# A change to a kernel

A Trainium2 kernel in Tile. Each change is traced through the code before it is run; then its result is given, and at the end why.

## The inputs

From the reference program:

~~~python
kernel_name = 'mk_conv_preact_d2_conv_nchw32_5b27bc'
~~~

The reference program's inputs, by name, type and shape:

~~~text
x: float32 [8, 32, 128, 128]
L0_conv_dct_w: float32 [256, 8, 1, 1]
L0_conv_w1: float32 [256, 256, 1, 1]
L0_conv_w2: float32 [256, 1, 3, 3]
L0_conv_w3: float32 [256, 256, 1, 1]
L0_conv_w4: float32 [256, 1, 3, 3]
L0_conv_w5: float32 [256, 256, 1, 1]
L0_conv_w6: float32 [256, 1, 3, 3]
L0_conv_inv_dct_w: float32 [256, 8, 1, 1]
L0_conv_agg_w: float32 [32, 256, 1, 1]
L1_conv_kernel: float32 [5, 5]
~~~

## The kernel

This version passes the check below. Parts that the changes do not touch are left out, as marked.

~~~python
from collections import deque
from contextlib import ExitStack
import concourse.bass as bass
import concourse.tile as tile
from concourse import mybir
from concourse._compat import with_exitstack
F32 = mybir.dt.float32
BF16 = mybir.dt.bfloat16
U32 = mybir.dt.uint32
AF = mybir.ActivationFunctionType
ALU = mybir.AluOpType
ORDERED = {mybir.EngineType.PE, mybir.EngineType.DVE, mybir.EngineType.Activation}
P = 128
C, K, H, W = 32, 8, 128, 128
CK = C * K
NO = 25
R = 8
NS = H // R
TW = 12
NT = 11
QW = TW + 4
HR = 38
HX = W + 4
SR = 6
EPS = 1e-5
C_ID = 2
C_B = 132
C_G = C_B + 152
C_G2 = C_G + 128
C_M32 = C_G2 + 32
C_M16 = C_M32 + 32
C_Q = C_M16 + 16
C_BASE = C_Q + 1
C_N = C_BASE + 4
# ... lines 35 to 51 left out
):
    nc = tc.nc
    NB = x.shape[0]
    const = ctx.enter_context(tc.tile_pool(name="const", bufs=1))
    keep = ctx.enter_context(tc.tile_pool(name="keep", bufs=1))
    xnp = ctx.enter_context(tc.tile_pool(name="xn", bufs=1))
    work = ctx.enter_context(tc.tile_pool(name="work", bufs=2))
    dram = ctx.enter_context(
        tc.tile_pool(name="dram", bufs=2, space=bass.MemoryType.DRAM)
    )
    ps_x = ctx.enter_context(
        tc.tile_pool(name="ps_x", bufs=5, space=bass.MemoryType.PSUM)
    )
    ps_d = ctx.enter_context(
        tc.tile_pool(name="ps_d", bufs=1, space=bass.MemoryType.PSUM)
    )
    def load_image(b, *engines):
        xn = xnp.tile([P, HR, HX], F32, name=f"xn_{b}", tag="xn")
        for rg in range(4):
            engine = engines[rg % len(engines)]
            s = slice(C * rg, C * (rg + 1))
            lo = 32 * rg - 3
            a, z = max(lo, 0), min(lo + HR, H)
            engine.dma_start(xn[s, a - lo : z - lo, 2 : 2 + W], x[b, :, a:z, :])
            for r in range(HR):
                y = lo + r
                if y < 0 or y >= H:
                    y = min(max(y, 0), H - 1)
                    engine.dma_start(
                        xn[s, r : r + 1, 2 : 2 + W], x[b, :, y : y + 1, :]
                    )
        return xn
    first = load_image(0, nc.scalar, nc.sync)
    cst = const.tile([P, C_N], F32, name="cst")
    nc.sync.dma_start(cst, consts)
    ident = cst[:, C_ID : C_ID + P]
    lw1 = const.tile([P, 2, CK], F32, name="lw1")
    lw3 = const.tile([P, 2, CK], F32, name="lw3")
    lw5 = const.tile([P, 2, CK], F32, name="lw5")
    ldct = const.tile([P, 2, 64], F32, name="ldct")
    lagg = const.tile([P, 2, C], F32, name="lagg")
    dwd = const.tile([P, 3, 2, 4, 3, C], F32, name="dwd")
    tb = [const.tile([P, 4, 4, W], F32, name=f"t{i}") for i in range(3)]
    tv = [const.tile([P, R + 2, W + 2], F32, name=f"tv{i}") for i in range(3)]
    for t in tv:
        nc.gpsimd.memset(t, 0.0)
    dwv = const.tile([P, 3, 9], F32, name="dwv")
    for n, w in enumerate((w2, w4, w6)):
        nc.sync.dma_start(dwv[:, n], w[P:CK].rearrange("p o a b -> p (o a b)"))
    band = const.tile([P, 5, P], F32, name="band")
    kb = const.tile([P, 25], F32, name="kb")
    ones = const.tile([C, P], F32, name="ones")
    nc.gpsimd.memset(ones, 1.0)
    neg = const.tile([P, 60], F32, name="neg")
    nc.vector.memset(neg, 0.0)
    nc.vector.tensor_copy(neg[:, 28:32], cst[:, C_B + 24 : C_B + 24 + P : 32])
    nplace = const.tile([P, 1], F32, name="nplace")
    nc.vector.tensor_scalar(nplace, cst[:, C_Q : C_Q + 1], -1.0, None, op0=ALU.mult)
    inner = const.tile([P, 2], F32, name="inner")
    for i in range(2):
        nc.vector.tensor_reduce(
            inner[:, i : i + 1],
            cst[:, C_M32 + 3 * i : C_M32 + C : 4],
            axis=mybir.AxisListType.X,
            op=ALU.add,
        )
    nc.vector.tensor_scalar(inner, inner, -1.0, 1.0, op0=ALU.mult, op1=ALU.add)
    with tc.tile_pool(name="setup", bufs=1) as sp:
        dwt = sp.tile([P, 3, 4, 9], F32, name="dwt")
        for n, w in enumerate((w2, w4, w6)):
# ... lines 122 to 127 left out
            for u in range(2):
                for dy in range(3):
                    s = slice(C * (u + dy), C * (u + dy + 1))
                    nc.gpsimd.tensor_tensor(
                        dwd[s, n, u],
                        cst[s, C_M32 : C_M32 + C]
                        .unsqueeze(1)
                        .unsqueeze(1)
                        .to_broadcast([C, 4, 3, C]),
                        dwt[s, n, :, 3 * dy : 3 * dy + 3].unsqueeze(3).to_broadcast([C, 4, 3, C]),
                        ALU.mult,
                    )
    xbp = ctx.enter_context(tc.tile_pool(name="xb", bufs=2))
    accp = ctx.enter_context(tc.tile_pool(name="acc", bufs=1))
    ps_dw = ctx.enter_context(
        tc.tile_pool(name="ps_dw", bufs=1, space=bass.MemoryType.PSUM)
    )
    dsum = keep.tile([P, R + 2, W + 2], F32, name="dsum")
    nc.gpsimd.memset(dsum, 0.0)
    held = set()
    xtd, xbd, idxd, x1d, stats = {}, {}, {}, {}, {}
    queues = {"D": deque(), "A": deque(), "P": deque(), "Q": deque()}
    PAIR = 1.95
    pairs = [0]
    now = [0]
    def push(task):
        want = next(task, None)
        if want:
            which, cost, *wait = want
            queues[which].append((cost, task, now[0] + (wait[0] if wait else 0)))
    def run(which, credit=1e9):
        q, took = queues[which], 0.0
        for _ in range(len(q) if which != "D" else 1000):
            i = next(
                (
                    i
                    for i, (c, _, at) in enumerate(q)
                    if at <= now[0] and (c != PAIR or pairs[0] < 2)
                ),
                None,
            )
            if i is None or took >= credit:
                break
            cost, task, _ = q[i]
            del q[i]
            took += cost
            pairs[0] += cost == PAIR
            push(task)
        if which == "Q":
            pairs[0] = 0
        return took
    def inverse_std(dst, var, tmp):
        nc.vector.tensor_scalar(tmp, var, EPS, None, op0=ALU.add)
        yield "A", 0
        nc.scalar.activation(tmp, tmp, AF.Sqrt)
        yield "D", 0.1
        nc.vector.reciprocal(dst, tmp)
    def group_stats(mv, name):
        lhsT = cst[:, C_G : C_G + P]
        mr = work.tile([P, 2], F32, name=f"mr_{name}", tag="mr")
        tmp = work.tile([P, 2], F32, name=f"tmp_{name}", tag="stmp")
        yield "P", 0
        pm = ps_x.tile([P, 512], F32, name=f"pm_{name}", tag="x")
# ... lines 191 to 198 left out
        pv = ps_x.tile([P, 512], F32, name=f"pv_{name}", tag="x")
# ... lines 200 to 204 left out
    def weights():
        natural, kc = {}, None
        for i, (name, w) in enumerate((("w1", w1), ("w3", w3), ("w5", w5))):
            t = accp.tile([P, 2, R * W // 2], F32, name=f"nat_{name}", tag=f"acc{i + 1}0")
# ... lines 209 to 212 left out
        kc = accp.tile([P, 2, R * W // 2], F32, name="w1_kc", tag="acc31")
# ... lines 214 to 219 left out
        for name, dst in (("w1", lw1), ("w3", lw3), ("w5", lw5)):
            for g in range(2):
                yield "P", 0
                ps = ps_x.tile([P, 512], F32, name=f"ps_{name}_{g}", tag="x")
# ... lines 224 to 230 left out
    def mixes():
        dq = work.tile([P, 2, K], F32, name="dq", tag="dq", bufs=1)
# ... lines 233 to 238 left out
        m8 = work.tile([P, 8], F32, name="m8", tag="m16", bufs=1)
        yield "D", 1.0, 10
        nc.vector.tensor_reduce(
            m8,
            cst[:, C_M32 : C_M32 + C].rearrange("p (a c) -> p c a", c=8),
            axis=mybir.AxisListType.X,
            op=ALU.add,
        )
        for m in range(2):
            nc.vector.tensor_tensor(
                ldct[:, m].rearrange("p (c i) -> p c i", i=K),
                m8.unsqueeze(2).to_broadcast([P, 8, K]),
                dq[:, m].unsqueeze(1).to_broadcast([P, 8, K]),
                ALU.mult,
            )
        iv = work.tile([P, 2, K], F32, name="iv", tag="iv", bufs=1)
        nc.sync.dma_start(iv, inv_w.rearrange("(m p) k a b -> p m (k a b)", p=P))
        ag = work.tile([C, CK], F32, name="ag", tag="xr")
        nc.sync.dma_start(ag, agg_w.rearrange("c i a b -> c (i a b)"))
        for m in range(2):
            yield "D", 0.5
            ib = work.tile([P, P], F32, name=f"ib_{m}", tag="xm")
            nc.vector.tensor_tensor(
                ib.rearrange("p (c k) -> p c k", k=K),
                cst[:, C_M16 : C_M16 + 16].unsqueeze(2).to_broadcast([P, 16, K]),
                iv[:, m].unsqueeze(1).to_broadcast([P, 16, K]),
                ALU.mult,
            )
            yield "P", 0
            ps = ps_x.tile([P, 512], F32, name=f"ps_ag_{m}", tag="x")[:, :C]
            nc.tensor.transpose(ps, ag[:, m * P : (m + 1) * P], ident[:C, :C])
            agt = work.tile([P, C], F32, name=f"agt_{m}", tag="agt")
            nc.scalar.copy(agt, ps)
            yield "P", 0
            ps2 = ps_x.tile([P, 512], F32, name=f"ps_ia_{m}", tag="x")[:, :C]
            nc.tensor.matmul(ps2, ib, agt, start=True, stop=True)
            nc.scalar.copy(lagg[:, m], ps2)
    def bands():
        nc.sync.dma_start(kb, k5.rearrange("a b -> (a b)").partition_broadcast(P))
        for dx in range(5):
            yield "D", 1.8
            nc.vector.tensor_scalar(
                band[:, dx], cst[:, 0:P], kb[:, dx : dx + 1], None, op0=ALU.mult
            )
            for i in range(1, 5):
                nc.vector.scalar_tensor_tensor(
                    band[:, dx],
                    cst[:, i : i + P],
                    kb[:, 5 * i + dx : 5 * i + dx + 1],
                    band[:, dx],
                    op0=ALU.mult,
                    op1=ALU.add,
                )
    def prep(b):
        xn = load_image(b, nc.gpsimd) if b else first
        yield "P", 0
        yield "D", 5.5
        st = work.tile([P, 8, 6], F32, name=f"st_{b}", tag="st")
        for i in range(8):
            nc.vector.bn_stats(
                st[:, i], xn[:, 3 + 4 * i : 7 + 4 * i, 2 : 2 + W]
            )
        mv = work.tile([P, 2], F32, name=f"mv_{b}", tag="mv")
        nc.vector.bn_aggr(mv, st.rearrange("p a b -> p (a b)"))
        yield "A", 0
        nc.scalar.copy(xn[:, :, 0:2], xn[:, :, 2:3].to_broadcast([P, HR, 2]))
        nc.scalar.copy(
            xn[:, :, 2 + W :], xn[:, :, 1 + W : 2 + W].to_broadcast([P, HR, 2])
        )
        mr = yield from group_stats(mv, f"a{b}")
        nc.vector.tensor_scalar(
            xn, xn, mr[:, 0:1], mr[:, 1:2], op0=ALU.subtract, op1=ALU.mult
        )
        push(sources(b, xn))
        idx = work.tile([P, 4, 8, K, 4], U32, name=f"idx_{b}", tag="idx", bufs=1)
        sq = dram.tile([NO // 2, 4, HR - 2, HX], F32, name=f"sq_{b}", tag="sq")
        for i in range((HR - 2) // SR):
            pd = ps_d.tile([P, SR // 2, HX], F32, name=f"pd_{b}_{i}", tag="pd")
            for aa in ((2, 4), (0, 0), (1, 1), (3, 2), (4, 3), (5, 5)):
                yield "D", PAIR
                push(squares(b, i, pd, xn, aa, sq, idx))
    def sources(b, xn):
        xl = dram.tile([H, W, C], F32, name=f"xl_{b}", tag="xl")
        for r in range(0, 32, 4):
            yield "P", 0
            pt = ps_x.tile([P, 4, P], F32, name=f"px_{b}_{r}", tag="x")
            for q in range(4):
                nc.tensor.transpose(pt[:, q], xn[:, 3 + r + q, 2 : 2 + W], ident)
            xs = work.tile([P, 4, P], F32, name=f"xs_{b}_{r}", tag="ct")
            nc.scalar.copy(xs, pt)
            for q in range(4):
                nc.gpsimd.dma_start(
                    xl.rearrange("(g r) x c -> r x g c", g=4)[r + q],
                    xs[:, q].rearrange("p (g c) -> p g c", c=C),
                )
        xt = xtd[b] = dram.tile([H, QW, NT, C], F32, name=f"xtd_{b}", tag="xtd")
        for j in range(QW):
            ta, tz = (1 if j < 2 else 0), (NT if j < 10 else NT - 1)
            xa = TW * ta + j - 2
            nc.gpsimd.dma_start(
                xt[:, j, ta:tz], xl[:, xa : xa + TW * (tz - ta - 1) + 1 : TW]
            )
        for ja, jz, t, at in ((0, 2, 0, 0), (10, QW, NT - 1, W - 1)):
            nc.gpsimd.dma_start(
                xt[:, ja:jz, t], xl[:, at : at + 1].to_broadcast([H, jz - ja, C])
            )
    def squares(b, i, pd, xn, aa, sq, idx):
        r0 = SR * i
        ds = []
        for e in range(2):
            o = 13 + 2 * aa[e] + e
            dy, dx = o // 5 - 2, o % 5 - 2
            ca, cz = max(0, -dx), min(HX, HX - dx)
            df = work.tile([P, SR, HX], F32, name=f"df_{b}_{i}_{o}", tag="df", bufs=4)
            nc.vector.tensor_sub(
                df[:, :, ca:cz],
                xn[:, r0 : r0 + SR, ca:cz],
                xn[:, r0 + dy : r0 + dy + SR, ca + dx : cz + dx],
            )
            ds.append((df, ca, cz))
        yield "A", 0
        for df, ca, cz in ds:
            nc.scalar.activation(df[:, :, ca:cz], df[:, :, ca:cz], AF.Square)
        yield "Q", 0
        for e in range(2):
            for h in range(2):
                df, ca, cz = ds[e]
                j = 2 * e + h
                nc.tensor.matmul(
                    pd[C * j : C * (j + 1), :, ca:cz],
                    neg[:, 28 - 4 * aa[e] : 60 - 4 * aa[e]],
                    df[:, SR // 2 * h : SR // 2 * (h + 1), ca:cz],
                    start=aa[0] == 2,
                    stop=aa[0] == 5,
                    skip_group_check=True,
                )
        if aa[0] < 5:
            return
        sm = work.tile([P, SR // 2, HX], F32, name=f"sm_{b}_{i}", tag="sm", bufs=1)
        nc.scalar.copy(sm, pd)
        for e in range(2):
            for h in range(2):
                j = 2 * e + h
                nc.gpsimd.dma_start(
                    sq[e::2, :, r0 + SR // 2 * h : r0 + SR // 2 * (h + 1)].rearrange(
                        "o g r x -> o g (r x)"
                    ),
                    sm[C * j : C * j + 24].rearrange("p r x -> p (r x)"),
                )
        q = {1: 0, 3: 1, 4: 2, 5: 3}.get(i)
        if q is not None:
            push(costs(b, q, sq, idx))
    def costs(b, i, sq, idx):
        yield "A", 0, 2
        while held:
            yield "A", 0, 1
        held.add(b)
        nc.gpsimd.dma_start(
            dsum[52:100, :, 1 : 1 + W],
# ... lines 398 to 407 left out
        v = work.tile([P, R, W + 2], F32, name=f"v_{b}_{i}", tag="v", bufs=1)
# ... lines 409 to 411 left out
        if i == 0:
            nc.vector.scalar_tensor_tensor(
                v[:, 0], dsum[:, 0], inner[:, 0:1], dsum[:, 1], op0=ALU.mult, op1=ALU.add
            )
        r1 = R - 1 if i == 3 else R
        nc.vector.tensor_add(v[:, :r1], v[:, :r1], dsum[:, 2 : 2 + r1])
        if i == 3:
            nc.vector.scalar_tensor_tensor(
                v[:, r1], dsum[:, R + 1], inner[:, 1:2], v[:, r1], op0=ALU.mult, op1=ALU.add
            )
        nc.vector.tensor_add(cost, v[:, :, 0:W], v[:, :, 1 : 1 + W])
        nc.vector.tensor_add(cost, cost, v[:, :, 2 : 2 + W])
        for h in range(0, R, 4):
            yield "P", 0
            pt = ps_x.tile([P, 4, P], F32, name=f"pt_{b}_{i}_{h}", tag="x")
            for q in range(4):
                nc.tensor.transpose(pt[:, q], cost[:, h + q], ident)
            if h:
                held.clear()
            ct = work.tile([P, 4, P], F32, name=f"ct_{b}_{i}_{h}", tag="ct")
            nc.scalar.copy(ct[:, :, 0 : 4 * NO], pt[:, :, 0 : 4 * NO])
            mx = work.tile([P, 16, K], F32, name=f"mx_{b}_{i}_{h}", tag="mx")
            for q in range(4):
                yield "D", 1.85
                y = 8 * i + h + q
                for rg in range(4):
                    c25 = ct[:, q, rg : rg + 4 * NO - 3 : 4]
                    nc.vector.max(mx[:, 4 * q + rg], c25)
                    nc.vector.max_index(
                        idx[:, rg, y // 4, :, y % 4], mx[:, 4 * q + rg], c25
                    )
        push(places(b, idx, i))
    def places(b, idx, i):
        if i == 0:
            idxd[b] = dram.tile([4, 8, K * 4, W], BF16, name=f"idxd_{b}", tag="idxd")
        yield "D", 2.6
        oc = work.tile([P, R, W + 2], F32, name=f"oc_{b}_{i}", tag="v", bufs=1)
        oc = oc.rearrange("p r w -> p (r w)")
        o, ct = oc[:, 0:256], oc[:, 256:512]
        nc.vector.tensor_copy(
            o.rearrange("p (g z) -> p g z", g=4),
            idx[:, :, 2 * i : 2 * i + 2].rearrange("p g s k y -> p g (s k y)"),
        )
        nc.vector.tensor_scalar(ct, o, 5.0, None, op0=ALU.is_ge)
        for lim in (10.0, 15.0, 20.0):
            nc.vector.scalar_tensor_tensor(ct, o, lim, ct, op0=ALU.is_ge, op1=ALU.add)
        nc.vector.scalar_tensor_tensor(o, ct, float(QW - 5), o, op0=ALU.mult, op1=ALU.add)
        o3 = o.rearrange("p (s y) -> p s y", y=4)
        nc.vector.tensor_tensor(
            o3,
            o3,
            cst[:, C_BASE : C_BASE + 4].unsqueeze(1).to_broadcast([P, 64, 4]),
            ALU.add,
        )
        yield "P", 0
        for h in range(2):
            pt = ps_x.tile([P, 512], F32, name=f"pi_{b}_{i}_{h}", tag="x")
            nc.tensor.transpose(pt[:, :P], o[:, h * P : (h + 1) * P], ident)
            li = work.tile([P, P], BF16, name=f"li_{b}_{i}_{h}", tag="li")
            nc.scalar.copy(li, pt[:, :P])
            nc.gpsimd.dma_start(
                idxd[b][2 * h : 2 * h + 2, 2 * i : 2 * i + 2].rearrange("g s k x -> g (s k) x"),
                li,
            )
        ready.add((b, i))
        if i == 3:
            ready.add(b)
    ready = set()
    xbs, xts, ibs, selss = {}, {}, {}, {}
    def gather_load(b, s4, g):
        if g == 0:
            xt = xts[b, s4] = work.tile([P, NT, C], F32, name=f"xt_{b}_{s4}", tag="xt", bufs=3)
            ys = [min(max(4 * s4 - 2 + r, 0), H - 1) for r in range(8)]
            if ys[7] - ys[0] == 7:
                nc.gpsimd.dma_start(
                    xt.rearrange("p t c -> p (t c)"),
                    xtd[b][ys[0] : ys[0] + 8].rearrange("r x t c -> (r x) (t c)"),
                )
            else:
                for r, y in enumerate(ys):
                    nc.gpsimd.dma_start(
                        xt[QW * r : QW * (r + 1)].rearrange("p t c -> p (t c)"),
                        xtd[b][y].rearrange("x t c -> x (t c)"),
                    )
        for k2 in range(2):
            ib = work.tile(
                [P, 2, 4, W], BF16, name=f"ib_{b}_{s4}_{g}_{k2}", tag="ib", bufs=5
            )
            k0 = 4 * g + 2 * k2
            nc.gpsimd.dma_start(
                ib.rearrange("p k y x -> p (k y x)"),
                idxd[b][s4 // 8, s4 % 8, 4 * k0 : 4 * k0 + 8]
                .rearrange("k x -> (k x)")
                .partition_broadcast(P),
            )
            ibs[b, s4, g, k2] = ib
    def gather_select(b, s4, g, k2=(0, 1)):
        for k2 in k2:
            sel = work.tile(
                [P, 2, 4, W], F32, name=f"sel_{b}_{s4}_{g}_{k2}", tag="sel", bufs=4
            )
            ib = ibs.pop((b, s4, g, k2))
            nc.scalar.activation(ib, ib, AF.Square, bias=nplace)
            nc.scalar.activation(sel, ib, AF.Relu, scale=-1.0, bias=1.0)
            selss[b, s4, g, k2] = sel
    def gather_pixels(b, s4, g):
        n, h = s4 // 2, s4 % 2
        if h == 0 and g == 0:
            xbs[b, n] = xbp.tile([P, 2, R, W], F32, name=f"xb_{b}_{n}", tag="xb")
        xb, xt = xbs[b, n], xts[b, s4]
        sels = [selss.pop((b, s4, g, k2)) for k2 in range(2)]
        pg = ps_x.tile([P, 4, W], F32, name=f"pg_{b}_{s4}_{g}", tag="x")
        for t in range(NT):
            xa, xz = TW * t, min(TW * (t + 1), W)
            for j in range(4):
                nc.tensor.matmul(
                    pg[C * j : C * (j + 1), :, xa:xz],
                    xt[:, t],
                    sels[j // 2][:, j % 2, :, xa:xz],
                    start=True,
                    stop=True,
                )
        nc.scalar.copy(xb[:, g, 4 * h : 4 * h + 4], pg)
        if h == 1 and g == 1:
            nc.gpsimd.dma_start(xbd[b][:, :, R * n : R * (n + 1)], xb)
    def rows_before_t(i, b, n):
        t = tb[i - 1]
        if n < NS:
            nc.sync.dma_start(t[0:64, :, 0], t[64:P, :, 3])
        else:
            nc.gpsimd.memset(t[0:64, :, 0], 0.0)
    def rows_before_v(i, b, n):
        v = tv[i - 1]
        if n < NS:
            nc.sync.dma_start(v[:, 0:2], v[:, R : R + 2])
        else:
            nc.gpsimd.memset(v[:, 0 : i + 1], 0.0)
    def pointwise_v(i, b, n, lhsT, src):
        v = tv[i - 1]
        if n == NS:
            nc.gpsimd.memset(v[:, i + 1 : 6], 0.0)
        r0, r1 = (i - 1 if n == 0 else 0), (R if n < NS else i - 1)
        for h in range(0, r1, 4):
            hr = min(4, r1 - h)
            ps = ps_x.tile([P, 4, W], F32, name=f"pv{i}_{b}_{n}_{h}", tag="x")
            for g in range(2):
                nc.tensor.matmul(
                    ps[:, :hr],
                    lhsT[:, g, P:CK],
# ... lines 561 to 564 left out
            a = max(h, r0)
            nc.scalar.copy(v[:, 2 + a : 2 + h + hr, 1 : 1 + W], ps[:, a - h : hr])
    def pointwise_t(i, b, n, lhsT, src):
        t = tb[i - 1]
        nb = 2 if n < NS else 1
        nr = 4 if n < NS else i - 1
        if n == NS and i == 1:
            nc.gpsimd.memset(t[:, :, 2], 0.0)
        else:
            for q in range(2):
                ps = ps_x.tile([P, 2, 2, W], F32, name=f"p{i}_{b}_{n}_{q}", tag="x")
                for e in range(2):
                    s = slice(C * (2 * q + e), C * (2 * q + e + 1))
                    for g in range(2):
                        rows = src(g)
                        for r in range(nr):
                            nc.tensor.matmul(
                                ps[C * r : C * (r + 1), e, :nb],
                                lhsT[:, g, s],
                                rows[:, r : r + 4 * nb - 3 : 4],
                                start=g == 0,
                                stop=g == 1,
                            )
                nc.scalar.copy(
                    t[: C * nr, 2 * q : 2 * q + 2, 2 : 2 + nb], ps[: C * nr, :, :nb]
                )
            for r in range(i - 1) if n == 0 else range(i - 1, 4) if n == NS else ():
                nc.gpsimd.memset(t[C * r : C * (r + 1), :, 2], 0.0)
        nc.sync.dma_start(t[64:P, :, 0:nb], t[0:64, :, 2 : 2 + nb])
        if nb == 2:
            nc.sync.dma_start(t[0:64, :, 1], t[64:P, :, 2])
    def depthwise_v(i, b, n):
        v = tv[i - 1]
        nr = R if n < NS else i
        out_ = accp.tile([P, R, W], F32, name=f"acc{i}_{b}_{n}_1", tag=f"acc{i}1")
        acc = out_[:, :nr]
        for k, (dy, dx) in enumerate(
            ((1, 1), (0, 0), (0, 1), (0, 2), (1, 0), (1, 2), (2, 0), (2, 1), (2, 2))
        ):
            tap = dwv[:, i - 1, 3 * dy + dx : 3 * dy + dx + 1]
            rows = v[:, dy : dy + nr, dx : dx + W]
            if k == 0:
                nc.scalar.activation(acc, rows, AF.Copy, scale=tap)
                yield out_
            else:
                nc.vector.scalar_tensor_tensor(
                    acc, rows, tap, acc, op0=ALU.mult, op1=ALU.add
                )
        yield
# ... lines 614 to 616 left out
    def depthwise_t(i, b, n):
        t = tb[i - 1].rearrange("p q (h k) w -> p q h k w", k=2)
        nb = 2 if n < NS else 1
        pt = [
            ps_dw.tile([P, 2, 2, W], F32, name=f"pw{i}_{b}_{n}_{u}", tag=f"dw{u}")
# ... lines 622 to 624 left out
        parts = ((1, 2), (0, 1)) if i != 2 and n < NS else ((0, 2),)
# ... lines 626 to 640 left out
        acc = accp.tile([P, R, W], F32, name=f"acc{i}_{b}_{n}_0", tag=f"acc{i}0")
        rows = acc.rearrange("p (k e) w -> p e k w", e=4)
# ... lines 643 to 649 left out
    def final_load(b, n):
# ... lines 651 to 654 left out
        xr = work.tile([P, 2 * W], F32, name=f"xr_{b}_{n}", tag="xr")
        xr = xr[:, : nr * nw].rearrange("p (r w) -> p r w", w=nw)
# ... lines 657 to 662 left out
        xf = xbp.tile([P, 2, R, W], F32, name=f"xf_{b}_{n}", tag="xf", bufs=1)
# ... lines 664 to 672 left out
    def final_dct(b, n, acc, xf, j0, j1):
        for r0 in range(0, R, 4):
            a, z = max(r0, j0), min(r0 + 4, j1)
            if a >= z:
                continue
            pc = [
                ps_x.tile([P, 4, W], F32, name=f"pc_{b}_{n}_{m}_{r0}", tag="x") for m in range(2)
            ]
            for h in range(2):
                for m in range(2):
                    o = 64 * ((h + m + 1) % 2)
                    nc.tensor.matmul(
                        pc[m][o : o + 64, : z - a],
                        ldct[64 * h : 64 * h + 64, m],
                        xf[64 * h : 64 * h + 64, m, a:z],
                        start=True,
                        stop=True,
                    )
            for m in range(2):
                nc.vector.tensor_mul(acc[m][:, a:z], acc[m][:, a:z], pc[m][:, : z - a])
    def final_add(b, n, acc, xr, j0, j1):
        ya = R * n - 3 + j0
        whole = j1 - j0 == R
        nr, nw = (2, W) if whole else (j1 - j0, C)
        pa = ps_x.tile([P, 512], F32, name=f"pa_{b}_{n}", tag="x")
        pa = pa[:, : nr * nw].rearrange("p (r w) -> p r w", w=nw)
        for m in range(2):
            for j in range(4):
                ra = 2 * j if whole else j0
                xa = 0 if whole else C * j
                nc.tensor.matmul(
                    pa[C * j : C * (j + 1)],
                    lagg[:, m],
                    acc[m][:, ra : ra + nr, xa : xa + nw],
                    start=m == 0,
                    stop=m == 1,
                )
        yield
        nc.vector.tensor_add(xr, xr, pa)
        nc.vector.bn_stats(stats[b][:, n], xr)
        for j in range(4):
            ra = ya + 2 * j if whole else ya
            xa = 0 if whole else C * j
            nc.gpsimd.dma_start(
                x1d[b][:, ra : ra + nr, xa : xa + nw], xr[C * j : C * (j + 1)]
            )
    def layer1(b):
        yield "D", 0.2
        mv = work.tile([P, 2], F32, name=f"mv1_{b}", tag="mv1")
        nc.vector.bn_aggr(mv, stats[b].rearrange("p a b -> p (a b)"))
        mr = yield from group_stats(mv, f"b{b}")
        dg = work.tile([C, 2, C], F32, name=f"dg_{b}", tag="dg")
# ... lines 725 to 729 left out
        pb = ps_x.tile([P, 512], F32, name=f"pb_{b}", tag="x")
# ... lines 731 to 733 left out
        bc = work.tile([P, 2, C], F32, name=f"bc_{b}", tag="bc")
        nc.scalar.copy(bc.rearrange("p a b -> p (a b)"), pb[:, : 2 * C])
        last = b == NB - 1
        if last:
            ends = xnp.tile([P, HR, HX], F32, name="ends", tag="xn")
# ... lines 739 to 741 left out
        def load(c):
            if last:
                m = work.tile([P, 2, 4, W], F32, name=f"xo_{c}", tag="sel", bufs=4)
                t = [ends[:, c // 4], ends[:, c // 4 + 1], m[:, 0], m[:, 1]]
            else:
                t = [
                    work.tile([P, 4, W], F32, name=f"{name}_{b}_{c}_{e}", tag=name)
# ... lines 749 to 758 left out
        def normalise(c):
            t = xys[c]
            for e in range(2):
                for i in range(4):
                    nc.vector.tensor_scalar(
                        t[3 - 2 * e][:, i],
                        t[e][:, i],
                        bc[:, 0, c + 4 * e + i : c + 4 * e + i + 1],
                        bc[:, 1, c + 4 * e + i : c + 4 * e + i + 1],
                        op0=ALU.subtract,
                        op1=ALU.mult,
                    )
        for c in range(0, C if last else 8, 8):
            load(c)
        push(middle(b, mr))
        for c in range(0, C, 8):
# ... lines 775 to 778 left out
            ps = [
                ps_x.tile([P, 4, W], F32, name=f"p5_{b}_{c}_{e}", tag="x") for e in range(2)
            ]
            t = xys.pop(c)
            for k, dx in enumerate((0, -2, -1, 1, 2)):
                xa, xz = max(0, -dx), min(W, W - dx)
                for h in range(2):
                    for e in range(2):
                        r, o = 64 * h, 64 * ((h + e) % 2)
                        nc.tensor.matmul(
                            ps[e][o : o + 64, :, xa:xz],
                            band[r : r + 64, dx + 2, r : r + 64],
                            t[3 - 2 * e][r : r + 64, :, xa + dx : xz + dx],
                            start=k == 0,
                            stop=k == 4,
                        )
            yield "D", 3.6 if last else 1.6
            if last and c + 8 < C:
                normalise(c + 8)
            for e in range(2):
                y = t[2 * e]
                nc.vector.tensor_add(y, y, ps[e])
                for a, z in ((0, 62), (66, P)):
# ... lines 802 to 804 left out
                    )
            if c + 8 < C and not last:
                yield "A", 0, 1
                load(c + 8)
        done.add((b, 0))
    def middle(b, mr):
        df = work.tile([P, SR, HX], F32, name=f"mid_{b}", tag="mid", bufs=1)
# ... lines 812 to 820 left out
        nc.vector.tensor_scalar(
# ... lines 822 to 825 left out
            op0=ALU.subtract,
            op1=ALU.mult,
        )
        for dy in range(5):
            if dy in (2, 4):
                yield "D", 2.0
            for dx in range(5):
                nc.vector.scalar_tensor_tensor(
# ... lines 834 to 836 left out
                    acc,
                    op0=ALU.mult,
                    op1=ALU.add,
                )
        for r in range(4):
            nc.gpsimd.dma_start(out[b, :, 62 + r], acc[C * r : C * (r + 1)])
        done.add((b, 1))
    done = set()
    steps = [(b, n) for b in range(NB) for n in range(NS + 1)]
    units = [
        (b, 2 * n + h, g) if n < NS else None
        for b, n in steps
        for h in range(2)
        for g in range(2)
    ]
    lws, funcs = (lw1, lw3, lw5), (AF.Relu, AF.Relu, AF.Sigmoid)
    accs, fins = {}, {}
    def unit(stage, u, *rest):
        if 0 <= u < len(units) and units[u]:
            if stage is gather_load:
                at = (units[u][0], units[u][1] % 8 // 2)
                until(lambda: at in ready, 4.0)
            stage(*units[u], *rest)
    def source(i, b, n):
        src = xbs.pop((b, n), None) if i == 1 else accs.pop((i - 1, b, n))
        return (lambda g: src[:, g]) if i == 1 else (lambda g: src[g])
    def end(b, n, xr, j0, j1):
        yield from final_add(b, n, accs.pop((3, b, n)), xr, j0, j1)
        if n == NS:
            push(layer1(b))
    total = 5.5 + 3.3 + 36 * 1.95 + 4 * 4.6 + 32 * 1.85 + 4 * 2.6 + 4 * 3.6 + 6.6
    owed = [0.0]
    def tick(b, i):
        now[0] += 1
        owed[0] += total / (NS - 2 if b else NS - 6) * (0.4 if i == 0 else 0.2)
        owed[0] -= run("D", owed[0]) if owed[0] > 0 else 0
        owed[0] = min(owed[0], 6.0)
    def turn(credit):
        now[0] += 1
        run("D", credit)
        run("A")
        run("P")
        run("Q")
    def until(cond, credit):
        while not cond():
            turn(credit)
    with tc.manual_schedule(engines=ORDERED):
# ... lines 884 to 886 left out
        xbd[0] = dram.tile([P, 2, H, W], F32, name="xbd_0", tag="xbd")
        for i in range(3):
            nc.gpsimd.memset(tb[i][0:64, :, 0], 0.0)
        for u in range(7):
            unit(gather_load, u)
            for _ in range({2: 3, 3: 1}.get(u, 0)):
                turn(4.0)
            unit(gather_select, u - 2)
            unit(gather_pixels, u - 3)
        u = 4
        dt = dv = kept = iter(())
        later = iter(())
        for s in range(len(steps) + 2):
            if s < len(steps):
                b, n = steps[s]
                if s == 2:
                    push(bands())
                if n == (0 if b else 4) and b + 1 < NB:
                    until(lambda: b in ready, 4.0)
                    push(prep(b + 1))
                if n == NS - 1 and b + 1 < NB:
                    until(lambda: b + 1 in ready, 4.0)
                    xbd[b + 1] = dram.tile([P, 2, H, W], F32, name=f"xbd_{b+1}", tag="xbd")
            for i in (3, 2, 1, 0):
# ... lines 911 to 913 left out
                if live:
                    bi, ni = steps[si]
                if live and i:
                    src = source(i, bi, ni)
                    pointwise_v(i, bi, ni, lws[i - 1], src)
                    new_v, new_t = depthwise_v(i, bi, ni), depthwise_t(i, bi, ni)
                    accs[i, bi, ni] = [None, next(new_v)]
                next(later, None)
                if live and not i:
                    if ni == 0:
                        x1d[bi] = dram.tile([C, H, W], F32, name=f"x1d_{bi}", tag="x1d")
                        stats[bi] = work.tile([P, NS + 1, 6], F32, name=f"stat_{bi}", tag="stat")
                    xr, xf, j0, j1 = fins.pop(si)
                run("P")
                if live and not i:
                    final_dct(bi, ni, accs[3, bi, ni], xf, j0, j1)
                run("Q")
                if s < len(steps):
                    unit(gather_select, u + 1, (0,))
                    unit(gather_load, u + 3)
                    tick(b, i)
                next(later, None)
                next(new_v, None)
                if live and i:
                    pointwise_t(i, bi, ni, lws[i - 1], src)
                next(kept, None)
                if s < len(steps):
                    unit(gather_pixels, u)
                next(dt, None)
                run("A")
                next(dv, None)
                if s < len(steps):
                    unit(gather_select, u + 1, (1,))
                    u += 1
                next(dt, None)
                kept, dv, dt = dv, new_v, new_t
                if live and not i:
                    later = end(bi, ni, xr, j0, j1)
                if not i and 0 <= s - 1 < len(steps):
                    fins[s - 1] = final_load(*steps[s - 1])
        next(kept, None)
        for _ in later:
            pass
        until(lambda: {(NB - 1, 0), (NB - 1, 1)} <= done, 4.0)
_INS = [
    "x",
# ... lines 960 to 970 left out
def _constants():
# ... lines 972 to 976 left out
    pair = (p % 32) // 2
    c[:, C_G : C_G + P] = (pair[:, None] == pair[None, :]) / 8.0
    c[:C, C_G2 : C_G2 + C] = (pair[:C, None] == pair[None, :C]) / 2.0
    c[p, C_M32 + p % 32] = 1.0
    c[p, C_M16 + p // 8] = 1.0
    c[:, C_Q] = p
    c[:, C_BASE : C_BASE + 4] = (p % TW)[:, None] + QW * np.arange(4)[None, :]
    return c
def kernel(**inputs):
    import numpy as _np
# ... lines 987 to 994 left out
    for name, a in given.items():
        a = _np.ascontiguousarray(a)
        arrays[f"in_{name}_dram"] = a
        args.append(
            nc.dram_tensor(
# ... lines 1000 to 1003 left out
    args.append(
        nc.dram_tensor("out_0_dram", shape, _mybir.dt.float32, kind="ExternalOutput").ap()
# ... lines 1006 to 1008 left out
    r = _run(nc, [arrays], core_ids=[0])
    return r.results[0]["out_0_dram"]
~~~

## The check

Each version is built for the chip and then run in the instruction-level simulator with its race detector on. The run must end, and the outputs must be finite and agree with the reference within bounds. A version can fail by a data race, a semaphore race, a deadlock, NaN or inf, wrong values, a read of memory that it has not written, or a refusal by the build. The simulator fills memory that was never written with NaN and refuses most reads of bytes that still belong to an earlier tile. Tile gives a tile its slot at its first write; tiles of one tag take their slots in the order in which the code first writes them, while other ready work may be reordered; a deadlock over slots is found when the kernel is built.

## Change 1, to the kernel above

~~~diff
--- before.py
+++ after.py
@@ -16,13 +16,15 @@
 NO = 25
 R = 8
 NS = H // R
-TW = 12
-NT = 11
+TW = 11
+NT = 12
+HW = W // 2
 QW = TW + 4
 HR = 38
 HX = W + 4
 SR = 6
 EPS = 1e-5
+NP = 3
 C_ID = 2
 C_B = 132
 C_G = C_B + 152
@@ -105,8 +107,24 @@
     neg = const.tile([P, 60], F32, name="neg")
     nc.vector.memset(neg, 0.0)
     nc.vector.tensor_copy(neg[:, 28:32], cst[:, C_B + 24 : C_B + 24 + P : 32])
+    place = cst[:, C_Q : C_Q + 1]
     nplace = const.tile([P, 1], F32, name="nplace")
-    nc.vector.tensor_scalar(nplace, cst[:, C_Q : C_Q + 1], -1.0, None, op0=ALU.mult)
+    nc.vector.tensor_scalar(nplace, place, -1.0, None, op0=ALU.mult)
+    ident_b = const.tile([P, P], BF16, name="ident_b")
+    nc.vector.tensor_copy(ident_b, ident)
+    half = const.tile([P, 1], F32, name="half")
+    base = const.tile([P, 4], F32, name="base")
+    nc.vector.tensor_scalar(half, place, float(HW), None, op0=ALU.is_ge)
+    nc.vector.scalar_tensor_tensor(
+        base,
+        half.to_broadcast([P, 4]),
+        -float(HW % TW),
+        cst[:, C_BASE : C_BASE + 4],
+        op0=ALU.mult,
+        op1=ALU.add,
+    )
+    nc.vector.tensor_scalar(half, base[:, 0:1], 0.0, float(TW), op0=ALU.is_lt, op1=ALU.mult)
+    nc.vector.tensor_scalar(base, base, half, None, op0=ALU.add)
     inner = const.tile([P, 2], F32, name="inner")
     for i in range(2):
         nc.vector.tensor_reduce(
@@ -318,30 +336,52 @@
                 yield "D", PAIR
                 push(squares(b, i, pd, xn, aa, sq, idx))
     def sources(b, xn):
-        xl = dram.tile([H, W, C], F32, name=f"xl_{b}", tag="xl")
+        xl = dram.tile([H, W, NP * C], BF16, name=f"xl_{b}", tag="xl")
         for r in range(0, 32, 4):
-            yield "P", 0
-            pt = ps_x.tile([P, 4, P], F32, name=f"px_{b}_{r}", tag="x")
-            for q in range(4):
-                nc.tensor.transpose(pt[:, q], xn[:, 3 + r + q, 2 : 2 + W], ident)
-            xs = work.tile([P, 4, P], F32, name=f"xs_{b}_{r}", tag="ct")
-            nc.scalar.copy(xs, pt)
-            for q in range(4):
+            rows = xn[:, 3 + r : 7 + r, 2 : 2 + W]
+            yield "A", 0
+            parts = [
+                work.tile([P, 4, W], BF16, name=f"part{s}_{b}_{r}", tag=f"part{s}", bufs=1)
+                for s in range(NP)
+            ]
+            rest = work.tile([P, 4, W], F32, name=f"rest_{b}_{r}", tag="rest", bufs=1)
+            nc.scalar.copy(parts[0], rows)
+            yield "D", 0.7
+            nc.vector.tensor_sub(rest, rows, parts[0])
+            yield "A", 0
+            nc.scalar.copy(parts[1], rest)
+            yield "D", 0.7
+            nc.vector.tensor_sub(parts[2], rest, parts[1])
+            for q0 in (0, 2):
+                yield "P", 0
+                pt = ps_x.tile([P, 2, 4, NP, C], BF16, name=f"px_{b}_{r}_{q0}", tag="x")
+                for q in range(2):
+                    for s in range(NP):
+                        nc.tensor.transpose(pt[:, q, :, s], parts[s][:, q0 + q], ident_b)
+                xs = work.tile([P, 2, 4, NP * C], BF16, name=f"xs_{b}_{r}_{q0}", tag="xs")
+                nc.scalar.copy(xs, pt.rearrange("p q g s c -> p q g (s c)"))
+                for q in range(2):
+                    nc.gpsimd.dma_start(
+                        xl.rearrange("(g r) x e -> r x g e", g=4)[r + q0 + q], xs[:, q]
+                    )
+        xt = xtd[b] = dram.tile([H, QW, NT, NP * C], BF16, name=f"xtd_{b}", tag="xtd")
+        for j in range(QW):
+            for f in range(2):
+                ta, tz = f * (NT // 2), (f + 1) * (NT // 2)
+                if j < 2 and f == 0:
+                    ta += 1
+                if HW * f + TW * (NT // 2 - 1) + j - 2 >= W:
+                    tz -= 1
+                xa = HW * f + TW * (ta - f * (NT // 2)) + j - 2
                 nc.gpsimd.dma_start(
-                    xl.rearrange("(g r) x c -> r x g c", g=4)[r + q],
-                    xs[:, q].rearrange("p (g c) -> p g c", c=C),
-                )
-        xt = xtd[b] = dram.tile([H, QW, NT, C], F32, name=f"xtd_{b}", tag="xtd")
-        for j in range(QW):
-            ta, tz = (1 if j < 2 else 0), (NT if j < 10 else NT - 1)
-            xa = TW * ta + j - 2
+                    xt[:, j, ta:tz], xl[:, xa : xa + TW * (tz - ta - 1) + 1 : TW]
+                )
+        jz = W + 2 - HW - TW * (NT // 2 - 1)
+        for ja, jz, t, at in ((0, 2, 0, 0), (jz, QW, NT - 1, W - 1)):
             nc.gpsimd.dma_start(
-                xt[:, j, ta:tz], xl[:, xa : xa + TW * (tz - ta - 1) + 1 : TW]
-            )
-        for ja, jz, t, at in ((0, 2, 0, 0), (10, QW, NT - 1, W - 1)):
-            nc.gpsimd.dma_start(
-                xt[:, ja:jz, t], xl[:, at : at + 1].to_broadcast([H, jz - ja, C])
-            )
+                xt[:, ja:jz, t], xl[:, at : at + 1].to_broadcast([H, jz - ja, NP * C])
+            )
+        sourced.add(b)
     def squares(b, i, pd, xn, aa, sq, idx):
         r0 = SR * i
         ds = []
@@ -443,7 +483,7 @@
         push(places(b, idx, i))
     def places(b, idx, i):
         if i == 0:
-            idxd[b] = dram.tile([4, 8, K * 4, W], BF16, name=f"idxd_{b}", tag="idxd")
+            idxd[b] = dram.tile([4, 8, 2, K * 4, HW], BF16, name=f"idxd_{b}", tag="idxd")
         yield "D", 2.6
         oc = work.tile([P, R, W + 2], F32, name=f"oc_{b}_{i}", tag="v", bufs=1)
         oc = oc.rearrange("p r w -> p (r w)")
@@ -460,7 +500,7 @@
         nc.vector.tensor_tensor(
             o3,
             o3,
-            cst[:, C_BASE : C_BASE + 4].unsqueeze(1).to_broadcast([P, 64, 4]),
+            base.unsqueeze(1).to_broadcast([P, 64, 4]),
             ALU.add,
         )
         yield "P", 0
@@ -469,22 +509,25 @@
             nc.tensor.transpose(pt[:, :P], o[:, h * P : (h + 1) * P], ident)
             li = work.tile([P, P], BF16, name=f"li_{b}_{i}_{h}", tag="li")
             nc.scalar.copy(li, pt[:, :P])
-            nc.gpsimd.dma_start(
-                idxd[b][2 * h : 2 * h + 2, 2 * i : 2 * i + 2].rearrange("g s k x -> g (s k) x"),
-                li,
-            )
+            for f in range(2):
+                nc.gpsimd.dma_start(
+                    idxd[b][i, 4 * h : 4 * h + 4, f],
+                    li[:, HW * f : HW * (f + 1)],
+                )
         ready.add((b, i))
         if i == 3:
             ready.add(b)
-    ready = set()
-    xbs, xts, ibs, selss = {}, {}, {}, {}
-    def gather_load(b, s4, g):
-        if g == 0:
-            xt = xts[b, s4] = work.tile([P, NT, C], F32, name=f"xt_{b}_{s4}", tag="xt", bufs=3)
+    ready, sourced = set(), set()
+    xbs, xts, ibs = {}, {}, {}
+    def gather_load(b, s4, f):
+        if f == 0:
+            xt = xts[b, s4] = work.tile(
+                [P, NT, NP * C], BF16, name=f"xt_{b}_{s4}", tag="xt", bufs=3
+            )
             ys = [min(max(4 * s4 - 2 + r, 0), H - 1) for r in range(8)]
             if ys[7] - ys[0] == 7:
                 nc.gpsimd.dma_start(
-                    xt.rearrange("p t c -> p (t c)"),
+                    xt[: 8 * QW].rearrange("p t c -> p (t c)"),
                     xtd[b][ys[0] : ys[0] + 8].rearrange("r x t c -> (r x) (t c)"),
                 )
             else:
@@ -493,46 +536,43 @@
                         xt[QW * r : QW * (r + 1)].rearrange("p t c -> p (t c)"),
                         xtd[b][y].rearrange("x t c -> x (t c)"),
                     )
-        for k2 in range(2):
-            ib = work.tile(
-                [P, 2, 4, W], BF16, name=f"ib_{b}_{s4}_{g}_{k2}", tag="ib", bufs=5
-            )
-            k0 = 4 * g + 2 * k2
-            nc.gpsimd.dma_start(
-                ib.rearrange("p k y x -> p (k y x)"),
-                idxd[b][s4 // 8, s4 % 8, 4 * k0 : 4 * k0 + 8]
-                .rearrange("k x -> (k x)")
-                .partition_broadcast(P),
-            )
-            ibs[b, s4, g, k2] = ib
-    def gather_select(b, s4, g, k2=(0, 1)):
-        for k2 in k2:
-            sel = work.tile(
-                [P, 2, 4, W], F32, name=f"sel_{b}_{s4}_{g}_{k2}", tag="sel", bufs=4
-            )
-            ib = ibs.pop((b, s4, g, k2))
+        ib = work.tile([P, K, 4, HW], BF16, name=f"ib_{b}_{s4}_{f}", tag="sel", bufs=4)
+        nc.gpsimd.dma_start(
+            ib.rearrange("p k y x -> p (k y x)"),
+            idxd[b][s4 % 8 // 2, s4 // 8 * 2 + s4 % 2, f].rearrange("k x -> (k x)").partition_broadcast(P),
+        )
+        ibs[b, s4, f] = ib
+    def gather_select(b, s4, f, part=None):
+        ib = ibs[b, s4, f]
+        if f == 0:
+            if part != 1:
+                nc.vector.tensor_scalar(ib, ib, place, None, op0=ALU.is_equal)
+            return
+        if part != 1:
             nc.scalar.activation(ib, ib, AF.Square, bias=nplace)
-            nc.scalar.activation(sel, ib, AF.Relu, scale=-1.0, bias=1.0)
-            selss[b, s4, g, k2] = sel
-    def gather_pixels(b, s4, g):
+        if part != 0:
+            nc.scalar.activation(ib, ib, AF.Relu, scale=-1.0, bias=1.0)
+    def gather_pixels(b, s4, f):
         n, h = s4 // 2, s4 % 2
-        if h == 0 and g == 0:
+        if h == 0 and f == 0:
             xbs[b, n] = xbp.tile([P, 2, R, W], F32, name=f"xb_{b}_{n}", tag="xb")
         xb, xt = xbs[b, n], xts[b, s4]
-        sels = [selss.pop((b, s4, g, k2)) for k2 in range(2)]
-        pg = ps_x.tile([P, 4, W], F32, name=f"pg_{b}_{s4}_{g}", tag="x")
-        for t in range(NT):
-            xa, xz = TW * t, min(TW * (t + 1), W)
-            for j in range(4):
-                nc.tensor.matmul(
-                    pg[C * j : C * (j + 1), :, xa:xz],
-                    xt[:, t],
-                    sels[j // 2][:, j % 2, :, xa:xz],
-                    start=True,
-                    stop=True,
-                )
-        nc.scalar.copy(xb[:, g, 4 * h : 4 * h + 4], pg)
-        if h == 1 and g == 1:
+        sel = ibs.pop((b, s4, f))
+        pg = ps_x.tile([P, 2, 4, HW], F32, name=f"pg_{b}_{s4}_{f}", tag="x")
+        for t in range(NT // 2):
+            xa, xz = TW * t, min(TW * (t + 1), HW)
+            for s in range(NP):
+                for j in range(4):
+                    nc.tensor.matmul(
+                        pg[C * j : C * (j + 1), :, :, xa:xz],
+                        xt[: 8 * QW, f * (NT // 2) + t, C * s : C * (s + 1)],
+                        sel[: 8 * QW, j : j + 5 : 4, :, xa:xz],
+                        start=s == 0,
+                        stop=s == NP - 1,
+                        skip_group_check=True,
+                    )
+        nc.scalar.copy(xb[:, :, 4 * h : 4 * h + 4, HW * f : HW * (f + 1)], pg)
+        if h == 1 and f == 1:
             nc.gpsimd.dma_start(xbd[b][:, :, R * n : R * (n + 1)], xb)
     def rows_before_t(i, b, n):
         t = tb[i - 1]
@@ -844,10 +884,10 @@
     done = set()
     steps = [(b, n) for b in range(NB) for n in range(NS + 1)]
     units = [
-        (b, 2 * n + h, g) if n < NS else None
+        (b, 2 * n + h, f) if n < NS else None
         for b, n in steps
         for h in range(2)
-        for g in range(2)
+        for f in range(2)
     ]
     lws, funcs = (lw1, lw3, lw5), (AF.Relu, AF.Relu, AF.Sigmoid)
     accs, fins = {}, {}
@@ -855,7 +895,7 @@
         if 0 <= u < len(units) and units[u]:
             if stage is gather_load:
                 at = (units[u][0], units[u][1] % 8 // 2)
-                until(lambda: at in ready, 4.0)
+                until(lambda: at in ready and at[0] in sourced, 4.0)
             stage(*units[u], *rest)
     def source(i, b, n):
         src = xbs.pop((b, n), None) if i == 1 else accs.pop((i - 1, b, n))
@@ -864,7 +904,7 @@
         yield from final_add(b, n, accs.pop((3, b, n)), xr, j0, j1)
         if n == NS:
             push(layer1(b))
-    total = 5.5 + 3.3 + 36 * 1.95 + 4 * 4.6 + 32 * 1.85 + 4 * 2.6 + 4 * 3.6 + 6.6
+    total = 5.5 + 3.3 + 8 * 1.4 + 36 * 1.95 + 4 * 4.6 + 32 * 1.85 + 4 * 2.6 + 4 * 3.6 + 6.6
     owed = [0.0]
     def tick(b, i):
         now[0] += 1
@@ -929,7 +969,7 @@
                     final_dct(bi, ni, accs[3, bi, ni], xf, j0, j1)
                 run("Q")
                 if s < len(steps):
-                    unit(gather_select, u + 1, (0,))
+                    unit(gather_select, u + 1, 0)
                     unit(gather_load, u + 3)
                     tick(b, i)
                 next(later, None)
@@ -943,7 +983,7 @@
                 run("A")
                 next(dv, None)
                 if s < len(steps):
-                    unit(gather_select, u + 1, (1,))
+                    unit(gather_select, u + 1, 1)
                     u += 1
                 next(dt, None)
                 kept, dv, dt = dv, new_v, new_t
~~~

### Trace

1. The diff, hunk by hunk.
- Constants: `TW` 12→11, `NT` 11→12, `HW` = 64, `QW` = 15, `NP` = 3.
- Setup: new `const` tiles `ident_b` (bf16), `half`, `base`; alias `place`.
- `sources`: `xl` and `xtd` become bf16, 96 wide. New `work` tags `part0..2`, `rest`, `xs`. `pt` becomes a bf16 PSUM tile [P,2,4,3,32] of tag `x`, written by transposes into `pt[:, q, :, s]`. New window DMAs, new set `sourced`.
- `places`: `idxd` is [4,8,2,32,64]; `base` replaces the `C_BASE` columns; two stores per `li`.
- `gather_load`: `xt` is bf16 on 120 partitions; `ib` [P,8,4,64] bf16 moves to tag `sel` (bufs 4); tag `ib` goes.
- `gather_select`: in place, VectorE `is_equal` for f=0, ScalarE for f=1.
- `gather_pixels`: `pg` [P,2,4,64] fp32, groups of three matmuls over `s`.
- `units`, `unit`, `total` and the `gather_select` arguments: issue order.

2. `base`. `_constants` prints `p % TW + QW*y`; parts of the rest of it, and of `costs`, `load`, `kernel`, are left out and not guessed. Is `base[:,0]` equal to `(p % 64) % 11`? p=64: 9−9=0. p=66: 0−9=−9, plus 11 gives 2. p=127: 6−9+11=8, and 63%11=8. All columns receive the same `half`. `half` is written by the `is_ge` line before its first read. The largest place is 3·15+10+4·15+4 = 119, below 120 and exact in bf16.

3. The split. `parts[0]` = bf16(rows), `rest` = rows − parts[0], `parts[1]` = bf16(rest), `parts[2]` = bf16(rest − parts[1]). Three 8-bit significands cover fp32's 24 bits, so the summed gather is close to exact. Each tile is written whole before it is read, and one generator uses these bufs=1 tags in sequence.

4. The bf16 transposes. `pt` holds 2·4·3·32·2 B = 1536 B, inside one 2 KiB bank. The output `pt[:, q, :, s]` has 4 runs of 32 elements, starting at byte (384q + 96g + 32s)·2, a multiple of 64. The Trainium skill, "PSUM — Partial Sum Buffer", states that transposes write the input dtype, and that those of 1- or 2-byte elements never accumulate and place each element correctly where runs have unit step, even length and 4-byte starts. All three conditions hold. A later transpose clears bits, not data. Input partition 32g+c lands at [g,s,c]. The ScalarE read of bf16 PSUM is legal, and the copy is issued right after, so the `x` slot is held over no yield.

5. Window DMAs into `xt[:, j, ta:tz]`. f=0, j=0: ta=1, xa=9, five columns 9..53. f=0, j=14: 67 < 128, xa=12, six columns up to 67. f=1, j=0: ta=6, xa=62, up to 117. f=1, j=10: 127 < 128, last column 127. f=1, j=11: 128 ≥ W, tz=11, columns 73..117. The edge `jz` = 130−64−55 = 11 fills j=11..14 of tile 11, and j=0,1 of tile 0 is filled likewise. Every element of `xtd` has one writer, all in bounds. `sourced.add(b)` with the new `until` puts those writes ahead of `gather_load` in issue order.

6. `idxd` layout. `o` columns are (g,s,k,y) with 64 per g; chunk h holds g = 2h, 2h+1, so `li` partition = (g%2)·64 + s·32 + ky. The destination `idxd[i, 4h:4h+4, f]` has 4×32 rows, second index 4h + 2(g%2) + s = 2g+s. The read uses i = s4%8//2 and 2·(s4//8) + s4%2. s4=13: g=1, block 5, i=2, s=1, index 3; the writer is h=0, partitions 96..127. The layouts match, and `at in ready` names the same i.

7. Tag `sel`. `ib` is 8·4·64·2 = 4096 B; `xo` of the same tag is 4096 B in fp32. Does the ring of 4 suffice? Prologue trip u loads u and consumes u−3: four live, and load u needs pixels u−4, issued a trip earlier. Main loop at u=4: load 7 is issued after pixels 3, with 4..7 live. A later trip loads u+3 after pixels u−1. The prologue selected up to unit 4 with `part=None`; the loop begins at 5, so none is selected twice. `xo` belongs to the last image, after its gathers. No slot cycle appears here.

8. `gather_select`. For f=0, `is_equal` against an fp32 pointer gives 0/1. For f=1, Square(ib − p) is 0 or at least 1 after bf16 rounding, and Relu(1 − ·) gives 1/0. Part 0 runs before part 1, and both a trip before pixels.

9. `gather_pixels`, accumulation. `pg` is 512 fp32, one bank. For tile t the order is s outer, j inner; j writes quadrant j only. s=0 with `start` clears the bank's bits on quadrant j and sets them on its columns; s=1,2 add there. Does the `start` of t+1 spoil t? It clears bits after group t has finished in that quadrant, and the data remain. The same skill page says groups in different quadrants of one bank are independent. The groups of one quadrant never overlap, so the sums stand. All matmuls contract partitions 0..119, one row tile, so no row-tile bank conflict arises.

10. Operands. `xt[:120, ...]` reads only written partitions on both load paths (8·15 rows). `sel[:120, j:j+5:4]` picks k=j and j+4, matching the old k = 4g+j. t=0: 2·4·11 = 88 columns; t=5: xa=55, xz=64, 72 columns. Both inputs are bf16 and the output is fp32. Odd widths put some bf16 starts at 2 mod 4 bytes; "SBUF — State Buffer" requires only element alignment. Columns 0..63 are all written before the copy into `xb[:, :, 4h:4h+4, half]`; four copies fill `xb`.

11. SBUF per partition. Removed: `ib` 5×2048 = 10240 B. Added: `xt` 3×(2304−1408) = 2688; parts 3072; `rest` 2048; `xs` 2×1536 = 3072; `ident_b` 256; `half` and `base` under 100 with padding. That is about 11200 B, a net growth near 1 KiB. The total cannot be formed, since some tag names are left out, so a refusal for space stays open as a small risk.

12. Issue order of `sources`. It now alternates A, D, P queues. `until` drives `turn`, which runs all of them, so `sourced` fills. `xn` has bufs=1; the next `load_image` is pushed after gathers of image b, which follow `sourced`, so its readers precede it. `xl` in `xn` reads come after the normalising `tensor_scalar`, as `push(sources)` follows that line.

13. Weighing. No certain fault was found. The riskiest new accesses are the strided bf16 transpose into PSUM, closed by the 64-byte-aligned runs of `pt[:, q, :, s]`, and the three-matmul sum in `pg`, closed by `start=s == 0` with one quadrant per j. The residual risks are a build refusal over about 1 KiB more SBUF or over the bf16 operands, then a slot cycle in code left out. The version is forecast to pass.

Verdict before the run: it passes the check (chance of passing: 66 in 100).

### Result

The version passed the check. It also gave the right result on a Trainium2 chip.

## Why change 1 passed

A near version deadlocked:

~~~text
DeadlockException: Deadlock detected!
Tile xn_3_26084 (needed by I-26085, InstDMACopy from kernel.py::77) is waiting for a slot of tag 'xn' of pool 'xn' (bufs=1); all of that tag's slots are held by xn_2_13667.
Tile xs_2_20_0_21390 (needed by I-21391, InstTensorCopy from kernel.py::362) is waiting for a slot of tag 'ct' of pool 'work' (bufs=2); all of that tag's slots are held by ct_2_1_4_20409, ct_2_2_0_21180.
Tile pv2_1_9_4_21548 (needed by I-21549, InstMatmult from kernel.py::598) is waiting for a slot of tag 'x' of pool 'ps_x' (bufs=5); all of that tag's slots are held by p3_1_8_0_21429, p3_1_8_1_21447, pg_1_22_0_21469, pv2_1_9_0_21544, px_2_20_0_21383.
[cut]
~~~

From that version to this one:

~~~diff
--- before.py
+++ after.py
@@ -359,5 +359,5 @@
                     for s in range(NP):
                         nc.tensor.transpose(pt[:, q, :, s], parts[s][:, q0 + q], ident_b)
-                xs = work.tile([P, 2, 4, NP * C], BF16, name=f"xs_{b}_{r}_{q0}", tag="ct")
+                xs = work.tile([P, 2, 4, NP * C], BF16, name=f"xs_{b}_{r}_{q0}", tag="xs")
                 nc.scalar.copy(xs, pt.rearrange("p q g s c -> p q g (s c)"))
                 for q in range(2):
~~~

The weakest place was the slot ring of `xs`. The change gives it `tag="xs"`; the near version kept `tag="ct"` (bufs=2), shared with `costs`. There `ct` is written by `nc.scalar.copy` and read by `nc.vector.max` only after later `yield "D", 1.85` steps, and `held.clear()` lets the next `costs` take the second slot.

The message shows both slots held by `ct_2_1_4` and `ct_2_2_0` while `xs_2_20_0` waits. ScalarE is in `ORDERED`, so it stops at that copy. `px_2_20_0` then keeps its `x` slot, and the other four holders, whose ids are later, wait for ScalarE copies behind it; `pv2_1_9_4` finds no bank and TensorE stops. The message is cut; the cycle likely closes through VectorE work that precedes the `max` reads and needs ScalarE or TensorE.

The rule comes from the code and the message: on an in-order engine, a first write must not wait for a slot whose readers are issued later and depend on that write or on work behind it on that engine. With its own tag, `xs` waits only for two DMAs issued right after an earlier copy.

The passing kernel also had `xs` on `ct`. There `sources` yielded only `"P"`, so its 8 trips likely ended before `costs` held both slots. The 16 new `"D"` yields stretch it into `costs`.

The trace in hindsight. The forecast holds on steps 4 to 10, which close the layout, alignment and accumulation risks. The trace missed the risk the near version exposes: step 1 lists the tag `xs` and step 11 counts its 3072 B, but step 12 notes the new queue order without testing it against the `ct` ring. Step 13 places a slot cycle "in code left out", though these lines are printed. The result settles the doubts on SBUF space, bf16 operands and slot cycles; the chip run confirms the bf16 transposes and the `pg` sums. Steps 2, 7 and 11 rested partly on left-out lines.

To carry over. When a change adds yields that stretch a task's issue order under a manual schedule, check every pool tag it shares: count how many slots the other task holds across its own yields, and whether the waiting first write sits on an in-order engine those readers depend on.
